# A change to a kernel

A Trainium2 kernel in raw Bass. Each change is traced through the code before it is run; then its result is given, and at the end why.

## The inputs

From the reference program:

~~~python
kernel_name = 'mk_xattn_seq_d4_seqx_r8_e28e34'
~~~

The reference program's inputs, by name, type and shape:

~~~text
x: float32 [128, 64, 128]
ctx_1024: float32 [128, 64, 128]
L0_xattn_Wq: float32 [128, 128]
L0_xattn_bq: float32 [128]
L0_xattn_Wk: float32 [128, 128]
L0_xattn_bk: float32 [128]
L0_xattn_Wv: float32 [128, 128]
L0_xattn_bv: float32 [128]
L0_xattn_Wo: float32 [128, 128]
L0_xattn_bo: float32 [128]
L0_xattn_ln1_g: float32 [128]
L0_xattn_ln1_b: float32 [128]
L0_xattn_W1: float32 [128, 512]
L0_xattn_b1: float32 [512]
L0_xattn_W2: float32 [512, 128]
L0_xattn_b2: float32 [128]
L0_xattn_ln2_g: float32 [128]
L0_xattn_ln2_b: float32 [128]
L1_xattn_Wq: float32 [128, 128]
L1_xattn_bq: float32 [128]
L1_xattn_Wk: float32 [128, 128]
L1_xattn_bk: float32 [128]
L1_xattn_Wv: float32 [128, 128]
L1_xattn_bv: float32 [128]
L1_xattn_Wo: float32 [128, 128]
L1_xattn_bo: float32 [128]
L1_xattn_W1: float32 [128, 512]
L1_xattn_b1: float32 [512]
L1_xattn_W2: float32 [512, 128]
L1_xattn_b2: float32 [128]
L2_xattn_Wt: float32 [128, 128]
L2_xattn_bt: float32 [128]
L2_xattn_Wv: float32 [128, 128]
L2_xattn_bv: float32 [128]
L2_xattn_Wg: float32 [128, 256]
L2_xattn_bg: float32 [128]
L2_xattn_gamma: float32 [128]
L2_xattn_beta: float32 [128]
L3_xattn_wq: float32 [128, 1024]
L3_xattn_wk: float32 [128, 1024]
L3_xattn_wv: float32 [128, 1024]
L3_xattn_wo: float32 [1024, 128]
L3_xattn_norm_w: float32 [128]
~~~

## The kernel

This version passes the check below. Parts that the changes do not touch are left out, as marked.

~~~python
from contextlib import ExitStack
import concourse.bass as bass
from concourse import mybir
F32 = mybir.dt.float32
BF16 = mybir.dt.bfloat16
ALU = mybir.AluOpType
ACT = mybir.ActivationFunctionType
AX = mybir.AxisListType
P = 128
B, L = 128, 64
GB = 8
TOK = GB * L
CH = TOK // P
G = B // GB
FT = 4
PAIRS = 8
LN_EPS = 1e-5
RMS_EPS = 1e-6
SCALE8 = 8.0 ** -0.5
NBANK = 8
NSLOT = 4
NSLOT_T = 2
DEPTH = 4
VEC = {n: i for i, n in enumerate(
    ["bq0", "bk0", "bv0", "bo0", "ln1_g", "ln1_b", "b2_0", "ln2_g", "ln2_b",
     "bq1", "bk1", "bv1", "bo1", "b2_1", "bt", "bvis", "bg", "norm_w"]
    + [f"b1_{l}_{j}" for l in range(2) for j in range(FT)])}
SQ = ["Wq0", "Wk0", "Wv0", "Wo0", "Wq1", "Wk1", "Wv1", "Wo1", "WtT", "WvisT", "WgtT", "WgvT"]
WCOL = {n: i * P for i, n in enumerate(SQ)}
_at = len(SQ) * P
for _n, _w in [("W1_0", 512), ("W2_0", 512), ("W1_1", 512), ("W2_1", 512),
               ("wq3", 1024), ("wk3", 1024), ("wv3", 1024), ("wo3", 1024)]:
    WCOL[_n] = _at
    _at += _w
WCOLS = _at
CCOL = {"ident": 0, "causal": 128, "m_sa": 192, "m_c": 196, "m_a": 200, "m_v": 202}
CCOLS = 202 + 128
def order(phase):
    chain = [("load",)]
    for l in range(2):
        chain += [("qk", l), ("v", l)] + [("pool",), ("vis",), ("gv",)] * (1 - l) +  [("att", l, s) for s in range(GB + DEPTH)] + [("attout", l)]
        if l == 0:
            chain += [("lnT", 0), ("lnZ", 0), ("lnF", 0)]
        chain += [("ffn", l)]
        if l == 0:
            chain += [("lnT", 1), ("lnZ", 1), ("lnF", 1)]
    chain += [("tp",), ("agree",), ("gate", 0), ("gate", 1), ("gate", 2),
              ("lnT", 2), ("lnZ", 2), ("lnY",), ("lnF", 2)]
    last = GB + DEPTH - 1
    finish = [("q3", p) for p in range(PAIRS)] + [("att3", s) for s in range(GB + DEPTH)] \
        + [("out3", k) for k in range(CH)]
    finish_after = {("load",): 3, ("qk", 0): 3, ("v", 0): 2,
                    ("att", 0, last - 2): 1, ("att", 0, last - 1): 1, ("att", 0, last): 1,
                    ("attout", 0): 1, ("lnT", 0): 2, ("lnZ", 0): 1, ("lnF", 0): 1, ("ffn", 0): 1,
                    ("lnT", 1): 2, ("lnZ", 1): 1, ("lnF", 1): 1, ("qk", 1): 1,
                    ("att", 1, last - 2): 1, ("att", 1, last - 1): 1}
    kv = [("k3", p) for p in range(PAIRS)] + [("v3", b) for b in range(GB)]
    kv_after = {("att", 1, last): 1, ("attout", 1): 1, ("ffn", 1): 1, ("tp",): 1, ("agree",): 2,
                ("gate", 0): 2, ("gate", 1): 2, ("gate", 2): 1, ("lnT", 2): 2, ("lnZ", 2): 2, ("lnY",): 1}
    if phase == "last":
        return finish
    weave(chain, kv, kv_after)
    if phase == "body":
        weave(chain, finish, finish_after)
    return chain
def weave(steps, fillers, after):
    assert sum(after.values()) == len(fillers)
    fillers = list(fillers)
    for step, n in after.items():
        i = steps.index(step) + 1
        steps[i:i] = fillers[:n]
        del fillers[:n]
def tiles_of(step):
    kind = step[0]
# ... lines 75 to 86 left out
    if kind in ("lnT", "lnF"):
# ... lines 88 to 98 left out
    if kind in ("gate", "lnZ", "lnY", "pool"):
# ... lines 100 to 102 left out
    if kind in ("k3", "v3", "q3"):
# ... lines 104 to 109 left out
def read_by(tile):
    kind, rest = (tile, ()) if isinstance(tile, str) else (tile[0], tile[1:])
    if kind in ("S", "PT"):
        return {"S": "exp_ready", "PT": "probT_ready"}[kind], GB * rest[0] + rest[1] + 1
    if kind in ("q", "k"):
        return {"q": "qm_ready", "k": "km_ready"}[kind], rest[0] + 1
    if kind in ("v", "O"):
        return {"v": "vm_ready", "O": "ctx_half"}[kind], 2 * rest[0] + rest[1] + 1
    if kind in ("o", "f"):
# ... lines 119 to 125 left out
    if kind in ("k3", "v3", "q3", "S3", "PT3", "O3"):
        name = {"S3": "exp3_ready", "PT3": "prob3T_ready", "O3": "ctx3_ready"}.get(kind, kind + "_ready")
        return name, rest[0] + 1
    return {"xT": "xT_ready", "cT": "cT_ready", "vis": "vis_ready", "gv": "gv_ready", "tp": "tp_ready",
            "gp": "gate_b", "ag": "centred", "y3": "out_ready"}[kind], 1
FINISH_TILES = ("q3", "S3", "PT3", "O3", "y3")
BANKS = {"chain": (0, 1, 2, 3), "fill": (4, 5, 6), "values": (7,)}
def banks_for(tile):
    if tile[0] == "O":
        return "values"
    return "fill" if tile[0] in ("k3", "v3") or is_finish(tile) else "chain"
def is_finish(tile):
    return (tile if isinstance(tile, str) else tile[0]) in FINISH_TILES
class Signal:
    def __init__(self, sem, per_group):
        self.sem, self.per_group = sem, per_group
    def __call__(self, group, n):
        return self.sem, group * self.per_group + n
class Turn:
    ON_BANK, BANK = {}, {}
    TILES = {ph: [t for s in order(ph) for t in tiles_of(s)] for ph in ("first", "body", "last")}
    def __init__(self, phase, j=0):
        self.phase, self.j = phase, j
        self.chain = {"first": 0, "body": j + 1, "last": None}[phase]
        self.finish = {"first": None, "body": j, "last": G - 1}[phase]
        self.before = {"first": lambda b: 0,
                       "body": lambda b: self.uses("first", b) + j * self.uses("body", b),
                       "last": lambda b: self.uses("first", b) + (G - 1) * self.uses("body", b)}[phase]
    def bank_in(self, phase, tile):
        banks = BANKS[banks_for(tile)]
        tiles = [t for t in self.TILES[phase] if banks_for(t) == banks_for(tile)]
        return banks[(tiles.index(tile) - len(tiles)) % len(banks)]
    def on_bank(self, phase, b):
        if (phase, b) not in self.ON_BANK:
            self.ON_BANK[phase, b] = [t for t in self.TILES[phase] if self.bank_in(phase, t) == b]
        return self.ON_BANK[phase, b]
    def fillings(self, phase, b):
        return [t for t in self.on_bank(phase, b) if t[0] != "O"]
    def uses(self, phase, b):
        return len(self.fillings(phase, b))
    def bank(self, tile):
        if (self.phase, tile) not in self.BANK:
            self.BANK[self.phase, tile] = self.bank_in(self.phase, tile)
        return self.BANK[self.phase, tile]
    def filled(self, tile):
        b = self.bank(tile)
        return self.before(b) + self.fillings(self.phase, b).index(tile) + 1
    def previous(self, tile):
        b = self.bank(tile)
        tiles = self.on_bank(self.phase, b)
        i = tiles.index(tile)
        if i:
            old = tiles[i - 1]
            return old, self.finish if is_finish(old) else self.chain
        if self.phase == "first":
            return None, None
        old = self.on_bank("body", b)[-1]
        assert not is_finish(old) and old == self.on_bank("first", b)[-1]
        return old, self.finish
def xattn_sequence_kernel(nc, x, ctx_in, weights, vectors, gamma_rows, beta_rows, constants, out):
    with ExitStack() as stack:
        def sb(name, shape, dt=F32):
            return stack.enter_context(nc.sbuf_tensor(name, shape, dt))
        def sem(name):
            return stack.enter_context(nc.semaphore(name))
        wt = sb("wt", [P, WCOLS])
        vec = sb("vec", [P, len(VEC)])
        cst = sb("cst", [P, CCOLS])
        ident_b = sb("ident_b", [P, P], BF16)
        causal_b = sb("causal_b", [P, L], BF16)
        gamma = sb("gamma", [P, P])
        beta = sb("beta", [P, P])
# ... lines 198 to 203 left out
        ident = cst[:, 0:P]
        def w(name, c0=0, n=P):
            return wt[:, WCOL[name] + c0:WCOL[name] + c0 + n]
        def v(name):
            return vec[:, VEC[name]:VEC[name] + 1]
        def c(name, k=0, n=1):
            return cst[:, CCOL[name] + k:CCOL[name] + k + n]
        x_in = sb("x_in", [P, CH, P])
        c_in = sb("c_in", [P, CH, P])
        y_out = sb("y_out", [P, CH, P])
        xT = sb("xT", [P, TOK])
        cT = sb("cT", [P, TOK])
        Qm = sb("Qm", [P, GB, 4, L])
        Km = sb("Km", [P, GB, 4, L])
        Vm = sb("Vm", [P, GB, P])
        half_ctx = sb("half_ctx", [P, 2, 4, L])
        aT = sb("aT", [P, GB, L])
        fT = sb("fT", [P, TOK])
        x1T = sb("x1T", [P, TOK])
        x2T = sb("x2T", [P, TOK])
        hT = sb("hT", [P, FT, TOK])
        stats = sb("stats", [P, CH, 6])
        stats_wait = sb("stats_wait", [P, 1])
        mv = sb("mv", [P, CH, 2])
# ... lines 228 to 230 left out
        pooled = sb("pooled", [P, GB])
        vis = sb("vis", [P, GB])
        gv = sb("gv", [P, GB])
        tpT = sb("tpT", [P, TOK])
        agree_in = sb("agree_in", [P, TOK])
        amax = sb("amax", [P, GB])
        asum = sb("asum", [P, GB])
        ainv = sb("ainv", [P, GB])
        route = sb("route", [P, TOK])
        gate = sb("gate", [P, TOK])
        y = sb("y", [P, CH, P])
        ynT = sb("ynT", [P, TOK])
        sq = sb("sq", [P, CH, P])
        msum = sb("msum", [P, CH])
        ms_eps = sb("ms_eps", [P, CH])
        rms = sb("rms", [P, CH])
        Q3 = sb("Q3", [P, PAIRS, GB, L])
        K3 = sb("K3", [P, PAIRS, GB, 2, L])
        V3 = sb("V3", [P, GB, PAIRS, 2, L])
        psum = [stack.enter_context(nc.psum_tensor(f"bank{i}", [P, 512], F32)) for i in range(NBANK)]
        bank_filled = [sem(f"bank_filled{i}") for i in range(NBANK)]
        signals = {}
        def signal(name, per_group):
            signals[name] = Signal(sem(name), per_group)
            return signals[name]
        x_loaded = signal("x_loaded", 32)
        y_out_free = signal("y_out_free", 16)
        out_ready = signal("out_ready", 1)
        xT_ready = signal("xT_ready", 1)
        cT_ready = signal("cT_ready", 1)
        qm_ready = signal("qm_ready", 2)
        km_ready = signal("km_ready", 2)
        vm_ready = signal("vm_ready", 4)
        pv_done = signal("pv_done", 16)
# ... lines 265 to 277 left out
        vis_ready = signal("vis_ready", 1)
        gv_ready = signal("gv_ready", 1)
        tp_ready = signal("tp_ready", 1)
# ... lines 281 to 295 left out
        ms_ready = signal("ms_ready", 1)
        rms_ready = signal("rms_ready", 1)
        yn_ready = signal("yn_ready", 1)
        ynT_ready = signal("ynT_ready", 1)
        k3_ready = signal("k3_ready", 8)
        v3_ready = signal("v3_ready", 8)
        q3_ready = signal("q3_ready", 8)
# ... lines 303 to 318 left out
        softmax01 = Softmax("", 2 * GB, SCALE8)
        softmax3 = Softmax("3", GB, 1.0)
        setup_loaded, setup_done = sem("setup_loaded"), sem("setup_done")
        def emptied(turn, tile):
            old, group = turn.previous(tile)
            if old is None:
                return None
            name, n = read_by(old)
            return signals[name](group, n)
        def filled(turn, tile):
            return bank_filled[turn.bank(tile)], turn.filled(tile)
        def run(eng, steps):
            for s in order("first"):
                steps(Turn("first"), s)
            with nc.Fori(0, G - 1, engines=(eng.engine,), hint_back_edge=True) as j:
                turn = Turn("body", j)
                for s in order("body"):
                    steps(turn, s)
            for s in order("last"):
                steps(Turn("last"), s)
        block = stack.enter_context(nc.Block())
        @block.sync
        def _(sp):
            sp.dma_start(wt[:, :], weights).then_inc(setup_loaded, 16)
            for dst, src in ((vec, vectors), (cst, constants), (gamma, gamma_rows)):
                sp.dma_start(dst[:, :], src).then_inc(setup_loaded, 16)
            sp.dma_start(beta[:, :], beta_rows).then_inc(y_out_free.sem, 16)
            def load(group):
                rows = x[bass.ds(group * TOK, TOK), :].rearrange("(c p) f -> p c f", p=P)
                sp.dma_start(x_in[:, :, :], rows).then_inc(x_loaded.sem, 16)
                rows = ctx_in[bass.ds(group * TOK, TOK), :].rearrange("(c p) f -> p c f", p=P)
                sp.dma_start(c_in[:, :, :], rows).then_inc(x_loaded.sem, 16)
            def store(group):
                sp.wait_ge(*out_ready(group, 1))
                rows = out[bass.ds(group * TOK, TOK), :].rearrange("(c p) f -> p c f", p=P)
                sp.dma_start(rows, y_out[:, :, :]).then_inc(y_out_free.sem, 16)
            load(0)
            sp.wait_ge(*xT_ready(0, 1))
            sp.wait_ge(*cT_ready(0, 1))
            load(1)
            with sp.Fori(0, G - 2) as j:
                store(j)
                sp.wait_ge(*xT_ready(j + 1, 1))
                sp.wait_ge(*cT_ready(j + 1, 1))
                load(j + 2)
            store(G - 2)
            store(G - 1)
            sp.wait_ge(y_out_free.sem, 16 * (G + 1))
        @block.tensor
        def _(pe):
            pe.wait_ge(setup_loaded, 16 * 4)
            pe.wait_ge(setup_done, 2)
            def fill(turn, tile, last):
                last.then_inc(bank_filled[turn.bank(tile)], 1)
            def mm(o, lhsT, rhs, start=True, stop=True):
                return nc.tensor.matmul(o, lhsT, rhs, start=start, stop=stop, skip_group_check=True)
            def linear(turn, tile, wname, src, c0=0):
                if emptied(turn, tile):
                    pe.wait_ge(*emptied(turn, tile))
                o = psum[turn.bank(tile)]
                fill(turn, tile, mm(o[:, :], w(wname, c0), src))
            def transpose4(turn, tile, src):
                if emptied(turn, tile):
                    pe.wait_ge(*emptied(turn, tile))
                o = psum[turn.bank(tile)]
                for k in range(CH):
                    last = nc.tensor.transpose(o[:, k * P:(k + 1) * P], src(k), ident)
                fill(turn, tile, last)
# ... lines 387 to 406 left out
            def steps(turn, step):
# ... lines 408 to 412 left out
                elif kind == "qk":
                    l = step[1]
                    if l == 0:
                        pe.wait_ge(*xT_ready(g, 1))
                        pe.wait_ge(*cT_ready(g, 1))
                    else:
                        pe.wait_ge(*ln_out(g, 2))
                    linear(turn, ("q", l), f"Wq{l}", xT[:, :] if l == 0 else x2T[:, :])
                    linear(turn, ("k", l), f"Wk{l}", cT[:, :])
                elif kind == "v":
                    l = step[1]
                    for hf in range(2):
                        if emptied(turn, ("v", l, hf)):
                            pe.wait_ge(*emptied(turn, ("v", l, hf)))
                        o = psum[turn.bank(("v", l, hf))]
                        for i in range(4):
# ... lines 429 to 439 left out
                        tile = ("S", l, b)
# ... lines 441 to 452 left out
                    def values(b):
                        tile = ("O", l, b // 4)
                        if b == 0:
                            pe.wait_ge(*vm_ready(g, 2 * l + 2))
                        if b % 4 == 0 and emptied(turn, tile):
                            pe.wait_ge(*emptied(turn, tile))
                        o = psum[turn.bank(tile)]
                        for t in range(4):
                            last = mm(o[32 * t:32 * t + 32, (b % 4) * P:(b % 4 + 1) * P],
                                      Vm[:, b, 32 * t:32 * t + 32], softmax01.probT[:, b % NSLOT_T, t, :])
                        last.then_inc(pv_done.sem, 1)
# ... lines 464 to 510 left out
                elif kind == "agree":
# ... lines 512 to 514 left out
                    if emptied(turn, "ag"):
                        pe.wait_ge(*emptied(turn, "ag"))
                    o = psum[turn.bank("ag")]
                    fill(turn, "ag", mm(o[:, :], ones[:, :], agree_in[:, :]))
                elif kind == "k3":
                    linear(turn, step, "wk3", cT[:, :], step[1] * P)
                elif kind == "v3":
                    b = step[1]
                    if emptied(turn, step):
                        pe.wait_ge(*emptied(turn, step))
                    o = psum[turn.bank(step)]
                    for c2 in range(2):
                        wv = w("wv3", 0, 1024).rearrange("i (p g d) -> i g p d", g=2, d=L)[:, c2]
                        last = mm(o[64 * c2:64 * c2 + 64, :], cT[:, b * L:(b + 1) * L], wv)
                    fill(turn, step, last)
                elif kind == "q3":
                    pe.wait_ge(*ynT_ready(turn.finish, 1))
                    linear(turn, step, "wq3", ynT[:, :], step[1] * P)
                elif kind == "att3":
                    g3, s = turn.finish, step[1]
                    def scores3(b):
                        if b == 0:
                            pe.wait_ge(*q3_ready(g3, PAIRS))
                            pe.wait_ge(*k3_ready(g3, PAIRS))
                            pe.wait_ge(*v3_ready(g3, GB))
                        tile = ("S3", b)
                        if emptied(turn, tile):
                            pe.wait_ge(*emptied(turn, tile))
                        o = psum[turn.bank(tile)]
                        for t in range(4):
                            for a in range(2):
                                last = mm(o[64 * a:64 * a + 64, t * P:(t + 1) * P], Q3[:, 2 * t + a, b, :],
                                          K3[:, 2 * t + a, b, :, :].rearrange("p g k -> p (g k)"), start=(t == 0))
                        fill(turn, tile, last)
# ... lines 549 to 574 left out
            run(pe, steps)
        @block.scalar
        def _(act):
            act.wait_ge(setup_loaded, 16 * 4)
            act.wait_ge(setup_done, 2)
            def steps(turn, step):
                kind, g = step[0], turn.chain
                if kind == "load":
                    act.wait_ge(*filled(turn, "xT"))
                    o = psum[turn.bank("xT")]
                    nc.scalar.activation(xT[:, :], o[:, :], ACT.Identity).then_inc(xT_ready.sem, 1)
                elif kind == "qk":
                    l = step[1]
                    tile = ("q", l)
                    act.wait_ge(*filled(turn, tile))
                    o = psum[turn.bank(tile)]
                    for k in range(4):
# ... lines 592 to 594 left out
                elif kind in ("att", "att3"):
# ... lines 596 to 598 left out
                    S_, PT_ = (("S3",), ("PT3",)) if three else (("S", step[1]), ("PT", step[1]))
# ... lines 600 to 623 left out
                elif kind == "lnF":
# ... lines 625 to 627 left out
                    if n < 2:
                        dst = (x1T, x2T)[n]
                        nc.scalar.activation(dst[:, :], o[:, :], ACT.Identity, bias=v(f"ln{n + 1}_b"),
                                             scale=v(f"ln{n + 1}_g")).then_inc(ln_out.sem, 1)
                    else:
                        nc.scalar.activation(ynT[:, :], o[:, :], ACT.Identity,
                                             scale=v("norm_w")).then_inc(ynT_ready.sem, 1)
                elif kind == "lnZ" and step[1] == 2:
                    act.wait_ge(*y_ready(g, 1))
                    for k in range(CH):
                        last = nc.scalar.activation(sq[:, k, :], y[:, k, :], ACT.Square, scale=P ** -0.5,
                                                    accum_out=msum[:, k:k + 1])
                    last.then_inc(square_done.sem, 1)
                elif kind == "ffn":
# ... lines 642 to 666 left out
                elif kind == "k3":
                    p = step[1]
                    act.wait_ge(*filled(turn, step))
                    o = psum[turn.bank(step)]
                    for c2 in range(2):
                        h = slice(64 * c2, 64 * c2 + 64)
                        last = nc.scalar.activation(K3[h, p, :, c2, :], o[h, :].rearrange("d (b k) -> d b k", b=GB),
                                                    ACT.Identity)
                    last.then_inc(k3_ready.sem, 1)
                elif kind == "v3":
                    b = step[1]
                    act.wait_ge(*filled(turn, step))
                    o = psum[turn.bank(step)]
                    for c2 in range(2):
                        h = slice(64 * c2, 64 * c2 + 64)
                        last = nc.scalar.activation(V3[h, b, :, c2, :], o[h, :].rearrange("k (p d) -> k p d", p=PAIRS),
                                                    ACT.Identity)
                    last.then_inc(v3_ready.sem, 1)
            run(act, steps)
        @block.gpsimd
        def _(pool):
            pool.memset(V3[:, :, :, :, :], 0.0)
            pool.memset(half[:, :], -0.5)
            pool.memset(ln_eps[:, :], LN_EPS)
            pool.memset(rms_eps[:, :], RMS_EPS)
            pool.memset(ones[:, :], 1.0).then_inc(setup_done, 1)
            pool.wait_ge(setup_done, 2)
            def steps(turn, step):
                kind, g = step[0], turn.chain
                if kind in ("att", "att3"):
                    three = kind == "att3"
                    s = step[-1]
                    sm, grp, n0 = (softmax3, turn.finish, 0) if three else (softmax01, g, GB * step[1])
                    if 0 <= s - 2 < GB:
                        b = s - 2
                        pool.wait_ge(*sm.rinv_ready(grp, n0 + b + 1))
                        pr = sm.prob[:, b % NSLOT]
                        ri = sm.rinv[:, b % NSLOT, :].unsqueeze(2).broadcast_to([P, 8, L])
                        nc.gpsimd.tensor_tensor(pr, pr, ri, ALU.mult).then_inc(sm.norm_ready.sem, 1)
                elif kind == "lnT":
                    n = step[1]
                    pool.wait_ge(*mv_ready(g, n + 1))
                    nc.gpsimd.tensor_tensor(var_eps[:, :], mv[:, :, 1], ln_eps[:, :], ALU.add)\
                        .then_inc(var_ready.sem, 1)
                    pool.wait_ge(*var_ready(g, n + 1))
                    nc.gpsimd.tensor_tensor(rstd[:, :], var_eps[:, :], half[:, :], ALU.pow)\
                        .then_inc(rstd_ready.sem, 1)
                elif kind == "lnY":
                    pool.wait_ge(*square_done(g, 1))
                    nc.gpsimd.tensor_tensor(ms_eps[:, :], msum[:, :], rms_eps[:, :], ALU.add)\
                        .then_inc(ms_ready.sem, 1)
                    pool.wait_ge(*ms_ready(g, 1))
                    nc.gpsimd.tensor_tensor(rms[:, :], ms_eps[:, :], half[:, :], ALU.pow)\
                        .then_inc(rms_ready.sem, 1)
            run(pool, steps)
        @block.vector
        def _(dve):
            dve.memset(K3[:, :, :, :, :], 0.0)
            dve.wait_ge(setup_loaded, 16 * 4)
            dve.tensor_copy(ident_b[:, :], ident)
            dve.tensor_copy(causal_b[:, :], c("causal", 0, L))
            for l in range(2):
                dve.tensor_scalar(bqm[:, l, :], c("m_sa", 0, 4), v(f"bq{l}"), None, ALU.mult)
            dve.tensor_scalar(bg_half[:, :], v("bg"), 0.5, None, ALU.mult).then_inc(setup_done, 1)
            dve.wait_ge(setup_done, 2)
            def seqs(ap):
                return ap.rearrange("p (b q) -> p b q", b=GB)
            def over_tokens(ap):
                return ap[:, :].unsqueeze(2).broadcast_to([P, GB, L])
            def steps(turn, step):
                kind, g = step[0], turn.chain
                if kind == "load":
                    dve.wait_ge(*filled(turn, "cT"))
                    o = psum[turn.bank("cT")]
                    nc.vector.tensor_copy(cT[:, :], o[:, :]).then_inc(cT_ready.sem, 1)
                elif kind == "qk":
                    l = step[1]
                    dve.wait_ge(*filled(turn, ("k", l)))
                    o = psum[turn.bank(("k", l))]
                    for k in range(4):
# ... lines 747 to 810 left out
                elif kind == "lnZ":
# ... lines 812 to 818 left out
                    last.then_inc(z_ready.sem, 1)
                    if n == 2:
                        dve.wait_ge(*z_ready(g, 3))
                        nc.vector.tensor_tensor(y[:, :, :], z[:, :, :],
                                                gamma[:, :].unsqueeze(1).broadcast_to([P, CH, P]), ALU.mult)\
                            .then_inc(y_a.sem, 1)
                        dve.wait_ge(*y_a(g, 1))
                        dve.wait_ge(y_out_free.sem, 16)
                        nc.vector.tensor_tensor(y[:, :, :], y[:, :, :],
                                                beta[:, :].unsqueeze(1).broadcast_to([P, CH, P]), ALU.add)\
                            .then_inc(y_ready.sem, 1)
# ... lines 830 to 832 left out
                    for k in range(CH):
                        last = nc.vector.tensor_scalar(z[:, k, :], y[:, k, :], rms[:, k:k + 1], None, ALU.mult)
                    last.then_inc(yn_ready.sem, 1)
                elif kind == "ffn":
                    l = step[1]
                    dve.wait_ge(*filled(turn, ("f", l)))
                    o = psum[turn.bank(("f", l))]
                    if l == 0:
# ... lines 841 to 896 left out
                elif kind == "out3" and step[1] == CH - 1:
                    dve.wait_ge(*filled(turn, "y3"))
                    o = psum[turn.bank("y3")]
                    dve.wait_ge(*y_out_free(turn.finish, 16))
                    nc.vector.tensor_tensor(y_out[:, :, :], o[:, :].rearrange("p (c f) -> p c f", c=CH),
                                            y[:, :, :], ALU.add).then_inc(out_ready.sem, 1)
            run(dve, steps)
def kernel(**inputs):
    import numpy as np
    import concourse.bacc as bacc
    from concourse.bass_utils import run_bass_kernel_spmd
    a = {k: np.asarray(val) for k, val in inputs.items()}
    l0, l1, l2, l3 = (lambda n: a["L0_xattn_" + n]), (lambda n: a["L1_xattn_" + n]), \
        (lambda n: a["L2_xattn_" + n]), (lambda n: a["L3_xattn_" + n])
    def rows_to_columns(m):
        n = m.shape[0] // P
        return m.reshape(n, P, m.shape[1]).transpose(1, 0, 2).reshape(P, -1)
    mats = {"Wq0": l0("Wq"), "Wk0": l0("Wk"), "Wv0": l0("Wv"), "Wo0": l0("Wo"),
            "Wq1": l1("Wq"), "Wk1": l1("Wk"), "Wv1": l1("Wv"), "Wo1": l1("Wo"),
            "WtT": l2("Wt").T, "WvisT": l2("Wv").T, "WgtT": l2("Wg")[:, :P].T, "WgvT": l2("Wg")[:, P:].T,
            "W1_0": l0("W1"), "W2_0": rows_to_columns(l0("W2")), "W1_1": l1("W1"), "W2_1": rows_to_columns(l1("W2")),
            "wq3": l3("wq"), "wk3": l3("wk"), "wv3": l3("wv"), "wo3": rows_to_columns(l3("wo"))}
    weights = np.ascontiguousarray(np.concatenate([mats[n] for n in WCOL], axis=1))
    vecs = {"bq0": l0("bq"), "bk0": l0("bk"), "bv0": l0("bv"), "bo0": l0("bo"), "ln1_g": l0("ln1_g"),
            "ln1_b": l0("ln1_b"), "b2_0": l0("b2"), "ln2_g": l0("ln2_g"), "ln2_b": l0("ln2_b"),
            "bq1": l1("bq"), "bk1": l1("bk"), "bv1": l1("bv"), "bo1": l1("bo"), "b2_1": l1("b2"),
            "bt": l2("bt"), "bvis": l2("bv"), "bg": l2("bg"), "norm_w": l3("norm_w")}
    for l, b1 in enumerate((l0("b1"), l1("b1"))):
        for j in range(FT):
            vecs[f"b1_{l}_{j}"] = b1[j * P:(j + 1) * P]
    vectors = np.ascontiguousarray(np.stack([vecs[n] for n in VEC], axis=1))
    f = np.arange(P)
    t, am, c2 = f // 32, (f // 16) % 2, (f // 8) % 2
    q, k = np.arange(P)[:, None] % L, np.arange(L)[None, :]
    constants = np.zeros((P, CCOLS), np.float32)
    constants[:, 0:P] = np.eye(P)
    constants[:, CCOL["causal"]:CCOL["causal"] + L] = np.where((k < q) | (q == 0), 0.0, -1e30)
    for i in range(4):
        constants[:, CCOL["m_sa"] + i] = (t // 2 == i // 2) & (am == i % 2)
        constants[:, CCOL["m_c"] + i] = (t % 2 == i // 2) & (c2 == i % 2)
    for i in range(2):
        constants[:, CCOL["m_a"] + i] = am == i
    constants[:, CCOL["m_v"]:CCOL["m_v"] + P] = c2[None, :] == (np.arange(P) // L)[:, None]
    arrays = {"x": np.ascontiguousarray(a["x"]).reshape(B * L, P),
              "ctx": np.ascontiguousarray(a["ctx_1024"]).reshape(B * L, P),
              "weights": weights, "vectors": vectors,
              "gamma": np.ascontiguousarray(np.broadcast_to(l2("gamma"), (P, P))),
              "beta": np.ascontiguousarray(np.broadcast_to(l2("beta"), (P, P))),
              "constants": constants}
    nc = bacc.Bacc("TRN2", target_bir_lowering=False, num_devices=1)
    args = [nc.dram_tensor("in_" + n, m.shape, mybir.dt.from_np(m.dtype), kind="ExternalInput").ap()
            for n, m in arrays.items()]
    args.append(nc.dram_tensor("out", (B * L, P), F32, kind="ExternalOutput").ap())
    xattn_sequence_kernel(nc, *args)
    r = run_bass_kernel_spmd(nc, [{"in_" + n: m for n, m in arrays.items()}], core_ids=[0])
    return r.results[0]["out"].reshape(B, L, P)
~~~

## The check

Each version is built for the chip and then run in the instruction-level simulator with its race detector on. The run must end, and the outputs must be finite and agree with the reference within bounds. A version can fail by a data race, a semaphore race, a deadlock, NaN or inf, wrong values, a read of memory that it has not written, or a refusal by the build. The simulator fills memory that was never written with NaN and refuses most reads of bytes that still belong to an earlier tile.

## Change 1, to the kernel above

~~~diff
--- before.py
+++ after.py
@@ -2,6 +2,7 @@
 import concourse.bass as bass
 from concourse import mybir
 F32 = mybir.dt.float32
+F32R = mybir.dt.float32r
 BF16 = mybir.dt.bfloat16
 ALU = mybir.AluOpType
 ACT = mybir.ActivationFunctionType
@@ -25,14 +26,15 @@
     ["bq0", "bk0", "bv0", "bo0", "ln1_g", "ln1_b", "b2_0", "ln2_g", "ln2_b",
      "bq1", "bk1", "bv1", "bo1", "b2_1", "bt", "bvis", "bg", "norm_w"]
     + [f"b1_{l}_{j}" for l in range(2) for j in range(FT)])}
-SQ = ["Wq0", "Wk0", "Wv0", "Wo0", "Wq1", "Wk1", "Wv1", "Wo1", "WtT", "WvisT", "WgtT", "WgvT"]
+SQ = ["Wq0", "Wv0", "Wo0", "Wq1", "Wv1", "Wo1", "WtT", "WvisT", "WgtT", "WgvT"]
 WCOL = {n: i * P for i, n in enumerate(SQ)}
 _at = len(SQ) * P
-for _n, _w in [("W1_0", 512), ("W2_0", 512), ("W1_1", 512), ("W2_1", 512),
-               ("wq3", 1024), ("wk3", 1024), ("wv3", 1024), ("wo3", 1024)]:
+for _n, _w in [("W1_0", 512), ("W2_0", 512), ("W1_1", 512), ("W2_1", 512), ("wo3", 1024)]:
     WCOL[_n] = _at
     _at += _w
 WCOLS = _at
+SPLIT = {"Wk0": 0, "Wk1": 128, "wk3": 256, "wv3": 1280, "wq3": 2304}
+SPLIT_COLS = 3328
 CCOL = {"ident": 0, "causal": 128, "m_sa": 192, "m_c": 196, "m_a": 200, "m_v": 202}
 CCOLS = 202 + 128
 def order(phase):
@@ -182,13 +184,15 @@
         old = self.on_bank("body", b)[-1]
         assert not is_finish(old) and old == self.on_bank("first", b)[-1]
         return old, self.finish
-def xattn_sequence_kernel(nc, x, ctx_in, weights, vectors, gamma_rows, beta_rows, constants, out):
+def xattn_sequence_kernel(nc, x, ctx_in, weights, split_weights, vectors, gamma_rows, beta_rows, constants, out):
     with ExitStack() as stack:
         def sb(name, shape, dt=F32):
             return stack.enter_context(nc.sbuf_tensor(name, shape, dt))
         def sem(name):
             return stack.enter_context(nc.semaphore(name))
         wt = sb("wt", [P, WCOLS])
+        w_high = sb("w_high", [P, SPLIT_COLS], F32R)
+        w_low = sb("w_low", [P, SPLIT_COLS], F32R)
         vec = sb("vec", [P, len(VEC)])
         cst = sb("cst", [P, CCOLS])
         ident_b = sb("ident_b", [P, P], BF16)
@@ -204,15 +208,19 @@
         ident = cst[:, 0:P]
         def w(name, c0=0, n=P):
             return wt[:, WCOL[name] + c0:WCOL[name] + c0 + n]
+        def w_split(name, c0=0, n=P):
+            at = SPLIT[name] + c0
+            return w_high[:, at:at + n], w_low[:, at:at + n]
         def v(name):
             return vec[:, VEC[name]:VEC[name] + 1]
         def c(name, k=0, n=1):
             return cst[:, CCOL[name] + k:CCOL[name] + k + n]
         x_in = sb("x_in", [P, CH, P])
         c_in = sb("c_in", [P, CH, P])
-        y_out = sb("y_out", [P, CH, P])
         xT = sb("xT", [P, TOK])
         cT = sb("cT", [P, TOK])
+        c_high = sb("c_high", [P, TOK + L], F32R)
+        c_low = sb("c_low", [P, TOK + L], F32R)
         Qm = sb("Qm", [P, GB, 4, L])
         Km = sb("Km", [P, GB, 4, L])
         Vm = sb("Vm", [P, GB, P])
@@ -221,7 +229,7 @@
         fT = sb("fT", [P, TOK])
         x1T = sb("x1T", [P, TOK])
         x2T = sb("x2T", [P, TOK])
-        hT = sb("hT", [P, FT, TOK])
+        hT = Km[:, :, :, :].rearrange("p b c k -> p (b c k)").rearrange("p (j n) -> p j n", j=FT)
         stats = sb("stats", [P, CH, 6])
         stats_wait = sb("stats_wait", [P, 1])
         mv = sb("mv", [P, CH, 2])
@@ -231,22 +239,21 @@
         pooled = sb("pooled", [P, GB])
         vis = sb("vis", [P, GB])
         gv = sb("gv", [P, GB])
-        tpT = sb("tpT", [P, TOK])
-        agree_in = sb("agree_in", [P, TOK])
+        tpT, agree_in, route, gate = (
+            Qm[:, :, :, :].rearrange("p b a q -> p (b a q)")[:, i * TOK:(i + 1) * TOK] for i in range(4))
         amax = sb("amax", [P, GB])
         asum = sb("asum", [P, GB])
         ainv = sb("ainv", [P, GB])
-        route = sb("route", [P, TOK])
-        gate = sb("gate", [P, TOK])
         y = sb("y", [P, CH, P])
-        ynT = sb("ynT", [P, TOK])
-        sq = sb("sq", [P, CH, P])
+        yn_high = sb("yn_high", [P, TOK], F32R)
+        yn_low = sb("yn_low", [P, TOK], F32R)
         msum = sb("msum", [P, CH])
         ms_eps = sb("ms_eps", [P, CH])
         rms = sb("rms", [P, CH])
         Q3 = sb("Q3", [P, PAIRS, GB, L])
         K3 = sb("K3", [P, PAIRS, GB, 2, L])
         V3 = sb("V3", [P, GB, PAIRS, 2, L])
+        w_stage = K3[:, :, :, :, :].rearrange("p a b c k -> p (a b c k)")[:, 0:SPLIT_COLS]
         psum = [stack.enter_context(nc.psum_tensor(f"bank{i}", [P, 512], F32)) for i in range(NBANK)]
         bank_filled = [sem(f"bank_filled{i}") for i in range(NBANK)]
         signals = {}
@@ -254,10 +261,12 @@
             signals[name] = Signal(sem(name), per_group)
             return signals[name]
         x_loaded = signal("x_loaded", 32)
-        y_out_free = signal("y_out_free", 16)
+        y_free = signal("y_free", 16)
         out_ready = signal("out_ready", 1)
         xT_ready = signal("xT_ready", 1)
         cT_ready = signal("cT_ready", 1)
+        c_high_ready = signal("c_high_ready", 1)
+        c_low_ready = signal("c_low_ready", 1)
         qm_ready = signal("qm_ready", 2)
         km_ready = signal("km_ready", 2)
         vm_ready = signal("vm_ready", 4)
@@ -296,6 +305,7 @@
         ms_ready = signal("ms_ready", 1)
         rms_ready = signal("rms_ready", 1)
         yn_ready = signal("yn_ready", 1)
+        yn_high_ready = signal("yn_high_ready", 1)
         ynT_ready = signal("ynT_ready", 1)
         k3_ready = signal("k3_ready", 8)
         v3_ready = signal("v3_ready", 8)
@@ -319,6 +329,8 @@
         softmax01 = Softmax("", 2 * GB, SCALE8)
         softmax3 = Softmax("3", GB, 1.0)
         setup_loaded, setup_done = sem("setup_loaded"), sem("setup_done")
+        split_loaded, w_high_ready, w_low_ready = sem("split_loaded"), sem("w_high_ready"), sem("w_low_ready")
+        keys_cleared = sem("keys_cleared")
         def emptied(turn, tile):
             old, group = turn.previous(tile)
             if old is None:
@@ -342,7 +354,8 @@
             sp.dma_start(wt[:, :], weights).then_inc(setup_loaded, 16)
             for dst, src in ((vec, vectors), (cst, constants), (gamma, gamma_rows)):
                 sp.dma_start(dst[:, :], src).then_inc(setup_loaded, 16)
-            sp.dma_start(beta[:, :], beta_rows).then_inc(y_out_free.sem, 16)
+            sp.dma_start(w_stage, split_weights).then_inc(split_loaded, 16)
+            sp.dma_start(beta[:, :], beta_rows).then_inc(y_free.sem, 16)
             def load(group):
                 rows = x[bass.ds(group * TOK, TOK), :].rearrange("(c p) f -> p c f", p=P)
                 sp.dma_start(x_in[:, :, :], rows).then_inc(x_loaded.sem, 16)
@@ -351,19 +364,19 @@
             def store(group):
                 sp.wait_ge(*out_ready(group, 1))
                 rows = out[bass.ds(group * TOK, TOK), :].rearrange("(c p) f -> p c f", p=P)
-                sp.dma_start(rows, y_out[:, :, :]).then_inc(y_out_free.sem, 16)
+                sp.dma_start(rows, y[:, :, :]).then_inc(y_free.sem, 16)
             load(0)
             sp.wait_ge(*xT_ready(0, 1))
-            sp.wait_ge(*cT_ready(0, 1))
+            sp.wait_ge(*c_low_ready(0, 1))
             load(1)
             with sp.Fori(0, G - 2) as j:
                 store(j)
                 sp.wait_ge(*xT_ready(j + 1, 1))
-                sp.wait_ge(*cT_ready(j + 1, 1))
+                sp.wait_ge(*c_low_ready(j + 1, 1))
                 load(j + 2)
             store(G - 2)
             store(G - 1)
-            sp.wait_ge(y_out_free.sem, 16 * (G + 1))
+            sp.wait_ge(y_free.sem, 16 * (G + 1))
         @block.tensor
         def _(pe):
             pe.wait_ge(setup_loaded, 16 * 4)
@@ -377,6 +390,15 @@
                     pe.wait_ge(*emptied(turn, tile))
                 o = psum[turn.bank(tile)]
                 fill(turn, tile, mm(o[:, :], w(wname, c0), src))
+            def split_mm(o, lhsT, rhs):
+                mm(o, lhsT[0], rhs[0], stop=False)
+                mm(o, lhsT[0], rhs[1], start=False, stop=False)
+                return mm(o, lhsT[1], rhs[0], start=False)
+            def split_linear(turn, tile, wname, src, c0=0):
+                if emptied(turn, tile):
+                    pe.wait_ge(*emptied(turn, tile))
+                o = psum[turn.bank(tile)]
+                fill(turn, tile, split_mm(o[:, :], w_split(wname, c0), src))
             def transpose4(turn, tile, src):
                 if emptied(turn, tile):
                     pe.wait_ge(*emptied(turn, tile))
@@ -414,13 +436,18 @@
                     l = step[1]
                     if l == 0:
                         pe.wait_ge(*xT_ready(g, 1))
-                        pe.wait_ge(*cT_ready(g, 1))
                     else:
                         pe.wait_ge(*ln_out(g, 2))
                     linear(turn, ("q", l), f"Wq{l}", xT[:, :] if l == 0 else x2T[:, :])
-                    linear(turn, ("k", l), f"Wk{l}", cT[:, :])
+                    if l == 0:
+                        pe.wait_ge(*c_low_ready(g, 1))
+                        if turn.phase == "first":
+                            pe.wait_ge(w_low_ready, 1)
+                    split_linear(turn, ("k", l), f"Wk{l}", (c_high[:, 0:TOK], c_low[:, 0:TOK]))
                 elif kind == "v":
                     l = step[1]
+                    if l == 0:
+                        pe.wait_ge(*cT_ready(g, 1))
                     for hf in range(2):
                         if emptied(turn, ("v", l, hf)):
                             pe.wait_ge(*emptied(turn, ("v", l, hf)))
@@ -517,19 +544,18 @@
                     o = psum[turn.bank("ag")]
                     fill(turn, "ag", mm(o[:, :], ones[:, :], agree_in[:, :]))
                 elif kind == "k3":
-                    linear(turn, step, "wk3", cT[:, :], step[1] * P)
+                    split_linear(turn, step, "wk3", (c_high[:, 0:TOK], c_low[:, 0:TOK]), step[1] * P)
                 elif kind == "v3":
                     b = step[1]
+                    two = slice(b * L, b * L + P)
                     if emptied(turn, step):
                         pe.wait_ge(*emptied(turn, step))
                     o = psum[turn.bank(step)]
-                    for c2 in range(2):
-                        wv = w("wv3", 0, 1024).rearrange("i (p g d) -> i g p d", g=2, d=L)[:, c2]
-                        last = mm(o[64 * c2:64 * c2 + 64, :], cT[:, b * L:(b + 1) * L], wv)
-                    fill(turn, step, last)
+                    fill(turn, step, split_mm(o[:, :], (c_high[:, two], c_low[:, two]),
+                                              w_split("wv3", b % 2 * TOK, TOK)))
                 elif kind == "q3":
                     pe.wait_ge(*ynT_ready(turn.finish, 1))
-                    linear(turn, step, "wq3", ynT[:, :], step[1] * P)
+                    split_linear(turn, step, "wq3", (yn_high[:, :], yn_low[:, :]), step[1] * P)
                 elif kind == "att3":
                     g3, s = turn.finish, step[1]
                     def scores3(b):
@@ -575,14 +601,18 @@
             run(pe, steps)
         @block.scalar
         def _(act):
+            act.wait_ge(split_loaded, 16)
+            nc.scalar.activation(w_high[:, :], w_stage, ACT.Identity).then_inc(w_high_ready, 1)
             act.wait_ge(setup_loaded, 16 * 4)
             act.wait_ge(setup_done, 2)
             def steps(turn, step):
                 kind, g = step[0], turn.chain
                 if kind == "load":
-                    act.wait_ge(*filled(turn, "xT"))
-                    o = psum[turn.bank("xT")]
-                    nc.scalar.activation(xT[:, :], o[:, :], ACT.Identity).then_inc(xT_ready.sem, 1)
+                    act.wait_ge(*filled(turn, "cT"))
+                    o = psum[turn.bank("cT")]
+                    nc.scalar.activation(c_high[:, 0:TOK], o[:, :], ACT.Identity)
+                    nc.scalar.activation(c_high[:, TOK:TOK + L], o[:, 0:L], ACT.Identity)\
+                        .then_inc(c_high_ready.sem, 1)
                 elif kind == "qk":
                     l = step[1]
                     tile = ("q", l)
@@ -630,12 +660,12 @@
                         nc.scalar.activation(dst[:, :], o[:, :], ACT.Identity, bias=v(f"ln{n + 1}_b"),
                                              scale=v(f"ln{n + 1}_g")).then_inc(ln_out.sem, 1)
                     else:
-                        nc.scalar.activation(ynT[:, :], o[:, :], ACT.Identity,
-                                             scale=v("norm_w")).then_inc(ynT_ready.sem, 1)
+                        nc.scalar.activation(yn_high[:, :], o[:, :], ACT.Identity,
+                                             scale=v("norm_w")).then_inc(yn_high_ready.sem, 1)
                 elif kind == "lnZ" and step[1] == 2:
                     act.wait_ge(*y_ready(g, 1))
                     for k in range(CH):
-                        last = nc.scalar.activation(sq[:, k, :], y[:, k, :], ACT.Square, scale=P ** -0.5,
+                        last = nc.scalar.activation(z[:, k, :], y[:, k, :], ACT.Square, scale=P ** -0.5,
                                                     accum_out=msum[:, k:k + 1])
                     last.then_inc(square_done.sem, 1)
                 elif kind == "ffn":
@@ -667,20 +697,24 @@
                 elif kind == "k3":
                     p = step[1]
                     act.wait_ge(*filled(turn, step))
+                    if turn.phase == "first" and p == 0:
+                        act.wait_ge(keys_cleared, 1)
                     o = psum[turn.bank(step)]
                     for c2 in range(2):
                         h = slice(64 * c2, 64 * c2 + 64)
-                        last = nc.scalar.activation(K3[h, p, :, c2, :], o[h, :].rearrange("d (b k) -> d b k", b=GB),
-                                                    ACT.Identity)
+                        own = (slice(0, 4, 3), slice(1, 3))[c2]
+                        last = nc.scalar.activation(
+                            K3[h, p].rearrange("d (m e) g k -> d m (e g) k", e=2)[:, :, own, :],
+                            o[h, :].rearrange("d (m e k) -> d m e k", e=2, k=L), ACT.Identity)
                     last.then_inc(k3_ready.sem, 1)
                 elif kind == "v3":
                     b = step[1]
                     act.wait_ge(*filled(turn, step))
                     o = psum[turn.bank(step)]
-                    for c2 in range(2):
-                        h = slice(64 * c2, 64 * c2 + 64)
-                        last = nc.scalar.activation(V3[h, b, :, c2, :], o[h, :].rearrange("k (p d) -> k p d", p=PAIRS),
-                                                    ACT.Identity)
+                    for half_of in range(2):
+                        h = slice(64 * half_of, 64 * half_of + 64)
+                        last = nc.scalar.activation(V3[h, (b + half_of) % GB, :, b % 2, :],
+                                                    o[h, :].rearrange("k (p d) -> k p d", p=PAIRS), ACT.Identity)
                     last.then_inc(v3_ready.sem, 1)
             run(act, steps)
         @block.gpsimd
@@ -690,6 +724,8 @@
             pool.memset(ln_eps[:, :], LN_EPS)
             pool.memset(rms_eps[:, :], RMS_EPS)
             pool.memset(ones[:, :], 1.0).then_inc(setup_done, 1)
+            pool.wait_ge(w_low_ready, 1)
+            pool.memset(K3[:, :, :, :, :], 0.0).then_inc(keys_cleared, 1)
             pool.wait_ge(setup_done, 2)
             def steps(turn, step):
                 kind, g = step[0], turn.chain
@@ -721,13 +757,14 @@
             run(pool, steps)
         @block.vector
         def _(dve):
-            dve.memset(K3[:, :, :, :, :], 0.0)
             dve.wait_ge(setup_loaded, 16 * 4)
             dve.tensor_copy(ident_b[:, :], ident)
             dve.tensor_copy(causal_b[:, :], c("causal", 0, L))
             for l in range(2):
                 dve.tensor_scalar(bqm[:, l, :], c("m_sa", 0, 4), v(f"bq{l}"), None, ALU.mult)
             dve.tensor_scalar(bg_half[:, :], v("bg"), 0.5, None, ALU.mult).then_inc(setup_done, 1)
+            dve.wait_ge(w_high_ready, 1)
+            dve.tensor_tensor(w_low[:, :], w_stage, w_high[:, :], ALU.subtract).then_inc(w_low_ready, 1)
             dve.wait_ge(setup_done, 2)
             def seqs(ap):
                 return ap.rearrange("p (b q) -> p b q", b=GB)
@@ -736,8 +773,13 @@
             def steps(turn, step):
                 kind, g = step[0], turn.chain
                 if kind == "load":
-                    dve.wait_ge(*filled(turn, "cT"))
+                    dve.wait_ge(*filled(turn, "xT"))
+                    nc.vector.tensor_copy(xT[:, :], psum[turn.bank("xT")][:, :]).then_inc(xT_ready.sem, 1)
+                    dve.wait_ge(*c_high_ready(g, 1))
                     o = psum[turn.bank("cT")]
+                    nc.vector.tensor_tensor(c_low[:, 0:TOK], o[:, :], c_high[:, 0:TOK], ALU.subtract)
+                    nc.vector.tensor_tensor(c_low[:, TOK:TOK + L], o[:, 0:L], c_high[:, TOK:TOK + L], ALU.subtract)\
+                        .then_inc(c_low_ready.sem, 1)
                     nc.vector.tensor_copy(cT[:, :], o[:, :]).then_inc(cT_ready.sem, 1)
                 elif kind == "qk":
                     l = step[1]
@@ -819,11 +861,11 @@
                     last.then_inc(z_ready.sem, 1)
                     if n == 2:
                         dve.wait_ge(*z_ready(g, 3))
+                        dve.wait_ge(*y_free(g, 16))
                         nc.vector.tensor_tensor(y[:, :, :], z[:, :, :],
                                                 gamma[:, :].unsqueeze(1).broadcast_to([P, CH, P]), ALU.mult)\
                             .then_inc(y_a.sem, 1)
                         dve.wait_ge(*y_a(g, 1))
-                        dve.wait_ge(y_out_free.sem, 16)
                         nc.vector.tensor_tensor(y[:, :, :], y[:, :, :],
                                                 beta[:, :].unsqueeze(1).broadcast_to([P, CH, P]), ALU.add)\
                             .then_inc(y_ready.sem, 1)
@@ -833,6 +875,11 @@
                     for k in range(CH):
                         last = nc.vector.tensor_scalar(z[:, k, :], y[:, k, :], rms[:, k:k + 1], None, ALU.mult)
                     last.then_inc(yn_ready.sem, 1)
+                elif kind == "lnF" and step[1] == 2:
+                    dve.wait_ge(*yn_high_ready(g, 1))
+                    o = psum[turn.bank(step)]
+                    nc.vector.scalar_tensor_tensor(yn_low[:, :], o[:, :], v("norm_w"), yn_high[:, :],
+                                                   ALU.mult, ALU.subtract).then_inc(ynT_ready.sem, 1)
                 elif kind == "ffn":
                     l = step[1]
                     dve.wait_ge(*filled(turn, ("f", l)))
@@ -897,8 +944,7 @@
                 elif kind == "out3" and step[1] == CH - 1:
                     dve.wait_ge(*filled(turn, "y3"))
                     o = psum[turn.bank("y3")]
-                    dve.wait_ge(*y_out_free(turn.finish, 16))
-                    nc.vector.tensor_tensor(y_out[:, :, :], o[:, :].rearrange("p (c f) -> p c f", c=CH),
+                    nc.vector.tensor_tensor(y[:, :, :], o[:, :].rearrange("p (c f) -> p c f", c=CH),
                                             y[:, :, :], ALU.add).then_inc(out_ready.sem, 1)
             run(dve, steps)
 def kernel(**inputs):
@@ -915,8 +961,11 @@
             "Wq1": l1("Wq"), "Wk1": l1("Wk"), "Wv1": l1("Wv"), "Wo1": l1("Wo"),
             "WtT": l2("Wt").T, "WvisT": l2("Wv").T, "WgtT": l2("Wg")[:, :P].T, "WgvT": l2("Wg")[:, P:].T,
             "W1_0": l0("W1"), "W2_0": rows_to_columns(l0("W2")), "W1_1": l1("W1"), "W2_1": rows_to_columns(l1("W2")),
-            "wq3": l3("wq"), "wk3": l3("wk"), "wv3": l3("wv"), "wo3": rows_to_columns(l3("wo"))}
+            "wq3": l3("wq"), "wk3": l3("wk"),
+            "wv3": l3("wv").reshape(P, PAIRS, 2, L).transpose(0, 2, 1, 3).reshape(P, -1),
+            "wo3": rows_to_columns(l3("wo"))}
     weights = np.ascontiguousarray(np.concatenate([mats[n] for n in WCOL], axis=1))
+    split_weights = np.ascontiguousarray(np.concatenate([mats[n] for n in SPLIT], axis=1))
     vecs = {"bq0": l0("bq"), "bk0": l0("bk"), "bv0": l0("bv"), "bo0": l0("bo"), "ln1_g": l0("ln1_g"),
             "ln1_b": l0("ln1_b"), "b2_0": l0("b2"), "ln2_g": l0("ln2_g"), "ln2_b": l0("ln2_b"),
             "bq1": l1("bq"), "bk1": l1("bk"), "bv1": l1("bv"), "bo1": l1("bo"), "b2_1": l1("b2"),
@@ -939,7 +988,7 @@
     constants[:, CCOL["m_v"]:CCOL["m_v"] + P] = c2[None, :] == (np.arange(P) // L)[:, None]
     arrays = {"x": np.ascontiguousarray(a["x"]).reshape(B * L, P),
               "ctx": np.ascontiguousarray(a["ctx_1024"]).reshape(B * L, P),
-              "weights": weights, "vectors": vectors,
+              "weights": weights, "split_weights": split_weights, "vectors": vectors,
               "gamma": np.ascontiguousarray(np.broadcast_to(l2("gamma"), (P, P))),
               "beta": np.ascontiguousarray(np.broadcast_to(l2("beta"), (P, P))),
               "constants": constants}
~~~

### Trace

1. Hunks in order.
 - `F32R` is added; `SQ`/`WCOL` lose Wk0, Wk1, wq3, wk3, wv3; `SPLIT` gives them 3328 columns.
 - New argument `split_weights`; `w_high`, `w_low`, `c_high`, `c_low`, `yn_high`, `yn_low` in F32R.
 - `y_out`, `ynT`, `sq` go; `hT` becomes a view of `Km`; `tpT, agree_in, route, gate` become views of `Qm`; `w_stage` is a view of `K3`.
 - Signals: `y_free` replaces `y_out_free`; `c_high_ready`, `c_low_ready`, `yn_high_ready`, `split_loaded`, `w_high_ready`, `w_low_ready`, `keys_cleared` are new.
 - SP loads `w_stage`, stores from `y`, waits on `c_low_ready`.
 - PE: `split_mm` for k, k3, v3, q3; v3 takes two sequences per fill.
 - ACT: `w_high`, `c_high`, `yn_high`, squares into `z`, new K3/V3 placement.
 - Pool clears K3; DVE makes `w_low`, xT, `c_low`, `yn_low`, and adds in place into `y`.
 - Host: `wv3` columns reordered, `split_weights` passed.

2. Space and columns. `wt` shrinks by 3328 columns and two 3328-column buffers arrive: +13312 B. `c_high`/`c_low` add 2·576·4 = 4608; `yn_*` add 4096. Removed: y_out 2048, hT 8192, four token buffers 8192, ynT 2048, sq 2048 = 22528. Net −512 B, so no more space is needed. Offsets 0, 128, 256, 1280, 2304, 3328 match widths 128, 128, 1024, 1024, 1024, and the host concatenates in `SPLIT` order. The args order matches the signature.

3. Does the staging in K3 race? SP's DMA raises `split_loaded` to 16; ACT waits for 16 and writes `w_high`; DVE waits `w_high_ready` and reads stage and `w_high`; Pool waits `w_low_ready` before `pool.memset(K3...)`; ACT waits `keys_cleared` at the first k3. The DVE memset of K3 is gone, so no other early writer exists. Each wait has one producer. No cycle: DVE raises `setup_done` before waiting on `w_high_ready`, and ACT produces that needing only the DMA. PE waits `w_low_ready` in phase first before its first split matmul, which implies `w_high` too.

4. Load step. ACT waits for the cT bank and writes 512 + 64 columns of `c_high`. DVE waits xT filled, copies xT, waits `c_high_ready(g,1)`, then writes both ranges of `c_low` and lastly cT. Could ACT and DVE collide on the cT bank? DVE touches it only after the second ACT instruction has signalled; ScalarE is a strict FIFO by the Trainium skill's PSUM page. Meanwhile DVE reads the xT bank, the neighbouring chain bank. `read_by("cT")` is `cT_ready`, raised by the final DVE reader, so release covers ACT too. Each subtraction has one PSUM input, as that page requires.

5. Could `c_high` be overwritten while PE reads the old context? The last k3/v3 comes after `lnY`, before the next load's transposes in PE's program order; ACT waits on that bank's fill. The skill's TensorE page has matmuls finishing in program order, which closes this. PE's k waits `c_low_ready`, v waits `cT_ready`; k3 and v3 come later on PE. SP's reload after `xT_ready` and `c_low_ready` follows both transposes.

6. v3 shapes. For b=0, `two` = 0:128, weight half 0; rows 0–63 go to V3[0] column group 0, rows 64–127 to V3[1] group 0. b=1: half 1; V3[1] rows 0–63 group 1, V3[2] rows 64–127 group 1. b=7: 448:576, inside TOK+L = 576; its upper rows are the copy of sequence 0 and go to V3[0] group 1. So even sequences keep rows-half c at group c, odd ones are swapped. Every other block stays zero from the memset.

7. Does K3 swap the same way? It views (e g) as four. For c2=0, `slice(0,4,3)` selects 0 and 3: even→g 0, odd→g 1. For c2=1, 1 and 2: even→g 1, odd→g 0. For odd b, key rows 0–63 thus carry head half 1, exactly V3's rows 0–63, group 1. Source and target are both [64, 4, 2, 64]. The output partitions still name the right head half. The host transpose gives columns (c2, p, d), as `w_split("wv3", b % 2 * TOK, TOK)` expects. Middle softmax lines are left out, but the S3 matmul's 64-column groups are intact.

8. Cross-step readiness of V3[0]: its rows 64–127 come only from step 7. `scores3` waits `v3_ready(g3, GB)` = all eight, so this holds. Old finish readers all end before `("att", 1, last)`, ahead of any kv.

9. y and the store. DVE waits `y_free(g,16)` = 16(g+1): g=0 needs beta; g=1 needs beta + store(0) = 32; g=15 needs 256, store(14) included. Store(g) is issued only after `out_ready(g,1)`, which follows that group's wait, so partial counts from a later DMA cannot meet it. Deadlock? In body j, out3 of group j precedes lnZ 2 of chain j+1; SP reaches store(j) with only earlier loads awaited. For body 14, store(14) stands after the loop. The final wait 16·17 matches 17 DMAs.

10. z now takes squares. DVE's z→y product has finished (`y_a` wait) before `y_ready`; ACT writes z after it. DVE rewrites z reading `rms`, which Pool makes after `square_done`; the DVE wait sits in left-out lines 830–832, but the same dependency protected `rms` and nothing there changed.

11. hT over Km. Layer l's scores precede ffn on PE, and hT is filled from ffn tiles PE fills later. Km for layer 1 is written after the k fill, which follows ffn 0's reads in PE order; next group likewise after ffn 1. Sizes: 8·4·64 = 2048 = 4·512. The ffn lines are left out.

12. Qm views: 4·512 = 2048. They are used from tp to gate 2, after scores of layer 1. ACT rewrites Qm at the next group's q fill, which PE starts after `xT_ready`, now from DVE in order behind its gate work. It holds.

13. yn. ACT writes `yn_high`, DVE waits for it and computes o·norm_w − yn_high with one PSUM input, then raises `ynT_ready`; q3 waits on that. Bank release for lnF 2 is in left-out `read_by` lines; if it names `ynT_ready`, both readers are covered. Earlier q3 reads precede on PE.

14. Arithmetic: `split_mm` opens with start=True, then adds high·low and low·high; the dropped low·low term is of second order. All F32R operands come from ACT or DVE writes to F32R tensors, none straight from DMA. Outputs span all 128 partitions and one bank. The Trainium skill does not say which writes a float32r matmul operand must come from.

15. No fault was found. The riskiest access is V3's wrapped, swapped placement, closed by `own = (slice(0, 4, 3), slice(1, 3))[c2]` and the wait for eight `v3_ready`. Remaining doubt lies in left-out lines and float32r build rules; a pass is expected.

Verdict before the run: it passes the check (chance of passing: 83 in 100).

### Result

The version passed the check.

## Why change 1 passed

A near version failed with a data race:

~~~text
PsumBankConflict: PSUM bank conflict (core 0): Activation READ(bank0) and the earlier DVE READ(bank0) both use PSUM bank 0, partitions 0-31, and nothing orders them: the earlier instruction is DVE instruction #7 and engine Activation is only synchronized with DVE instructions through #5.
Prior Instruction I-2654 : DVE TensorCopy wait:S[bank_filled0]>=1 out=[dt.float32@cT_set:[[512, 128], [1, 512]]] in=[dt.float32@bank0_set:[[512, 128], [1, 512]]]  update:S[cT_ready]++1
Current Instruction I-1804 : ACT Activation wait:S[bank_filled0]>=1 out=[dt.float32r@c_high_set:[[576, 128], [1, 512]]] in=[dt.float32@bank0_set:[[512, 128], [1, 512]], 0, 1, 0] func=ActivationFunctionType.Identity 
~~~

From that version to this one:

~~~diff
--- before.py
+++ after.py
@@ -129,5 +129,5 @@
         name = {"S3": "exp3_ready", "PT3": "prob3T_ready", "O3": "ctx3_ready"}.get(kind, kind + "_ready")
         return name, rest[0] + 1
-    return {"xT": "xT_ready", "cT": "c_low_ready", "vis": "vis_ready", "gv": "gv_ready", "tp": "tp_ready",
+    return {"xT": "xT_ready", "cT": "cT_ready", "vis": "vis_ready", "gv": "gv_ready", "tp": "tp_ready",
             "gp": "gate_b", "ag": "centred", "y3": "out_ready"}[kind], 1
 FINISH_TILES = ("q3", "S3", "PT3", "O3", "y3")
@@ -447,4 +447,6 @@
                 elif kind == "v":
                     l = step[1]
+                    if l == 0:
+                        pe.wait_ge(*cT_ready(g, 1))
                     for hf in range(2):
                         if emptied(turn, ("v", l, hf)):
@@ -607,7 +609,4 @@
                 kind, g = step[0], turn.chain
                 if kind == "load":
-                    act.wait_ge(*filled(turn, "xT"))
-                    o = psum[turn.bank("xT")]
-                    nc.scalar.activation(xT[:, :], o[:, :], ACT.Identity).then_inc(xT_ready.sem, 1)
                     act.wait_ge(*filled(turn, "cT"))
                     o = psum[turn.bank("cT")]
@@ -775,11 +774,12 @@
                 kind, g = step[0], turn.chain
                 if kind == "load":
-                    dve.wait_ge(*filled(turn, "cT"))
+                    dve.wait_ge(*filled(turn, "xT"))
+                    nc.vector.tensor_copy(xT[:, :], psum[turn.bank("xT")][:, :]).then_inc(xT_ready.sem, 1)
+                    dve.wait_ge(*c_high_ready(g, 1))
                     o = psum[turn.bank("cT")]
-                    nc.vector.tensor_copy(cT[:, :], o[:, :]).then_inc(cT_ready.sem, 1)
-                    dve.wait_ge(*c_high_ready(g, 1))
                     nc.vector.tensor_tensor(c_low[:, 0:TOK], o[:, :], c_high[:, 0:TOK], ALU.subtract)
                     nc.vector.tensor_tensor(c_low[:, TOK:TOK + L], o[:, 0:L], c_high[:, TOK:TOK + L], ALU.subtract)\
                         .then_inc(c_low_ready.sem, 1)
+                    nc.vector.tensor_copy(cT[:, :], o[:, :]).then_inc(cT_ready.sem, 1)
                 elif kind == "qk":
                     l = step[1]
~~~

The easiest place to break was the cT bank, which two engines now read: ACT for `c_high`, and DVE for `c_low` and `cT`. In this version DVE first copies xT from its own bank, then executes `dve.wait_ge(*c_high_ready(g, 1))`, and only afterwards reads the cT bank. `c_high_ready` is raised by the second of ACT's two activations on that bank, so all DVE reads follow all ACT reads.

The near version issued the DVE `tensor_copy` into `cT` before that wait. ACT and DVE both waited only for the same fill, and the message names exactly that pair: I-2654 (TensorCopy to `cT_set`) and I-1804 (Activation to `c_high_set`), both reading bank 0, partitions 0-31, with "nothing orders them". The deciding rule is in the message and on the Trainium skill's PSUM page: a ScalarE read with a VectorE read on one bank and quadrant collides when nothing orders them.

Moving the `cT` copy last has two consequences, both handled. `read_by` gives `"cT": "cT_ready"`, so the bank is released after its last reader. PE waits on `cT_ready` before the layer-0 `v` matmuls, since `c_low_ready` no longer implies that `cT` is written. What omitting either line alone would do is not run.

On a chip. No chip run of this version is shown, and a pass in the simulator leaves that open.

The trace in hindsight. Step 4 decided it: it asked whether ACT and DVE meet on the cT bank, closed that with the `c_high_ready` wait, and checked the release through `cT_ready`. Step 5 closed the new `cT_ready` wait before `v`. The recount agrees: 22016 B added against 22528 B removed gives −512 B, and 17 DMAs raise `y_free` to 272 = 16·17. Steps 7, 10, 11 and 13 rested partly on left-out lines: the softmax middle, the wait for `rms`, the ffn body and the release of the lnF tile. The pass settles step 14's doubt for this build: the float32r operands are accepted and the values stay within bounds.

To carry over. When a change lets a second engine read a PSUM bank, check that a semaphore orders the two readers even though both only read, that the bank's release names the signal of whichever access now comes last, and that every consumer's wait names a signal that implies that what it reads is written.
